# A change to a kernel

A Trainium2 kernel in raw Bass. Each change is traced through the code before it is run; then its result is given, and at the end why.

## The kernel

This version passes the check below. Parts that the changes do not touch are left out, as marked.

~~~python
from contextlib import ExitStack
import numpy as np
import concourse.bass as bass
from concourse import mybir
F32 = mybir.dt.float32
F32R = mybir.dt.float32r
U32 = mybir.dt.uint32
I32 = mybir.dt.int32
ALU = mybir.AluOpType
ACT = mybir.ActivationFunctionType
AX = mybir.AxisListType
P = 128
GRAPHS = 16
# ... lines 14 to 20 left out
EXPERTS = 8
HALVES = 2
TOP = 2
EPS = 1e-5
TILE = 256
TT = TILE // P
SLOTS = 4
FIRST = 5
RING = 2 * SLOTS
DENSE = 2
ROUTED = GRAPHS - DENSE
TILES = ROUTED * NODES * TOP // TILE + EXPERTS - 1
STREAMED = SLOTS * (GRAPHS - FIRST)
LAST = TILES - STREAMED
# ... lines 35 to 41 left out
TAKEN = SLOTS * TILE
# ... lines 43 to 48 left out
CONV_A = 3
# ... lines 50 to 52 left out
IH = CONV_B + TAPS_B
HH = IH + 6
CONV_S = HH + 3
# ... lines 56 to 68 stand in the diff
C_DU = C_TRI + P
C_DV = C_DU + 1
C_IOTA = C_DV + 1
C_BASE = C_IOTA + EXPERTS + 1
C_START = C_BASE + EXPERTS
C_TID = C_START + EXPERTS
# ... lines 75 to 85 stand in the diff
ROOT_MAGIC = 0x5F3759DF
ROUTER_GAP = 3
ROUTER_PRE = 12
# ... lines 89 to 96 left out
def constants():
    c = np.zeros((P, CCOLS), np.float32)
# ... lines 99 to 107 left out
    c[:, C_BASE:C_BASE + EXPERTS] = np.arange(EXPERTS) * REGION
    c[:, C_START:C_START + EXPERTS] = np.arange(EXPERTS) * REGION // P
    c[:, C_TID:C_TID + NT] = np.arange(P)[:, None] + P * np.arange(NT) - NODES
# ... lines 111 to 116 stand in the diff
    r[:, R_ID] = (TOKENS + np.arange(LAST * TILE)).astype(np.uint32).view(np.float32)
    return r
def gnn_moe(nc, x, adj_t, weights, vectors, consts, pads, routed, w_all, out):
# ... lines 120 to 122 left out
    with ExitStack() as ctx:
        def sb(name, shape, dt=F32):
            return ctx.enter_context(nc.sbuf_tensor(name, shape, dt))
        def bank(name):
            return ctx.enter_context(nc.psum_tensor(name, [P, 512], F32))
        def sem(name):
            return ctx.enter_context(nc.semaphore(name))
        with ExitStack() as early:
# ... lines 131 to 133 left out
            gates_raw = once("gates_raw", [P, 9 * P])
            w1_raw = once("w1_raw", [P, 16 * P])
            w_s = once("w_s", [P, EXPERTS, XCOLS], F32R)
# ... lines 137 to 143 stand in the diff
        ge = [sb(f"ge{i}", [P, HALVES, TILE]) for i in range(2)]
        pick_w = [sb(f"pick_w{i}", [P, TT, EXPERTS]) for i in range(4)]
        own_w = [sb(f"own_w{i}", [P, TT]) for i in range(4)]
        wd = [sb(f"wd{i}", [P, XCOLS], F32R) for i in range(DENSE_BUFFERS)]
        xd_h = [sb(f"xd_h{i}", [P, NODES], F32R) for i in range(DENSE)]
        xd_l = [sb(f"xd_l{i}", [P, NODES], F32R) for i in range(DENSE)]
        late_end = sb("late_end", [P, 512])
        w_hi = sb("w_hi", [P, SPLIT_BLOCKS * P], F32R)
        w_lo = sb("w_lo", [P, SPLIT_BLOCKS * P], F32R)
        vec = sb("vec", [P, VCOLS])
        dv = sb("dv", [P, 10])
        cst = sb("cst", [P, CCOLS])
        tri_r = sb("tri_r", [P, P], F32R)
# ... lines 157 to 195 left out
        x1_d = [sb(f"x1_d{i}", [P, NT, P]) for i in range(DENSE - 1)] + [x1]
        w_d = [sb(f"w_d{i}", [P, NT, EXPERTS]) for i in range(DENSE)]
        rows = [sb(f"row{i}", [P, NT, ROW]) for i in range(2)]
# ... lines 199 to 213 left out
        y_last = [tile[:, t, h * TILE:(h + 1) * TILE].rearrange("p (t d) -> p t d", t=TT)
                  for tile in (adj, ex) for t in range(NT) for h in range(NODES // TILE)]
        y_last += [x_ln[:, t:t + TT, :] for t in range(0, NT, TT)]
        y_last += [gh[:, 0:TILE].rearrange("p (t d) -> p t d", t=TT)]
        ids = sb("ids", [P, LAST, TT], U32)
# ... lines 219 to 247 left out
        LOGITS, RANKS, COUNTS = C2[:, 0:32], C2[:, 32:64], C2[:, 64:64 + EXPERTS]
        XT, HID, YO = (H1, G2), (H0, G0), (Y, G1)
        w_loaded, w_hi_done, w_lo_done = (
            {name: sem(f"{what}_{name}") for name in parts} for what in ("w_loaded", "w_hi", "w_lo"))
        vec_loaded, ident_loaded, cst_loaded = sem("vec_loaded"), sem("ident_loaded"), sem("cst_loaded")
        conv_summed = sem("conv_summed")
        zeroed, rows_set, ones_set, half_set = sem("zeroed"), sem("rows_set"), sem("ones_set"), sem("half_set")
        dv_step, dv_pow = sem("dv_step"), sem("dv_pow")
        w1_loaded, w2_loaded, w1_hi, w12_ready, w12_stored = map(
            sem, ("w1_loaded", "w2_loaded", "w1_hi", "w12_ready", "w12_stored"))
        beta_set, pe_br, br_set, pe_b1, b1_set = map(sem, ("beta_set", "pe_br", "br_set", "pe_b1", "b1_set"))
        pads_stored, add_begun = sem("pads_stored"), sem("add_begun")
        x_ln_loaded, x_res_loaded, adj_loaded, out_set = map(
            sem, ("x_ln_loaded", "x_res_loaded", "adj_loaded", "out_set"))
        rows_out = [sem(f"rows_out{i}") for i in range(2)]
        pe_xnT, pe_xT, pe_conv1, pe_s, pe_msg, pe_router, pe_dist, pe_rank, pe_conv2, pe_msgT = map(
            sem, ("pe_xnT", "pe_xT", "pe_conv1", "pe_s", "pe_msg", "pe_router", "pe_dist", "pe_rank",
                  "pe_conv2", "pe_msgT"))
        pe_conv_s = sem("pe_conv_s")
        pe_nmp, pe_r, pe_z, pe_hn, pe_n, pe_outT = map(sem, ("pe_nmp", "pe_r", "pe_z", "pe_hn", "pe_n", "pe_outT"))
        xnT_f32, xlT_f32, h1_f32, s_f32, msg_f32, msg_done, gap_tanh, uv_hi, exp_done = map(
            sem, ("xnT_f32", "xlT_f32", "h1_f32", "s_f32", "msg_f32", "msg_done", "gap_tanh", "uv_hi", "exp_done"))
        both_f32, xc_hi, nmp_hi, r_tanh, z_tanh, gh_f32, n_tanh = map(
            sem, ("both_f32", "xc_hi", "nmp_hi", "r_tanh", "z_tanh", "gh_f32", "n_tanh"))
        ln1_step, xl_ready, ln2_step, nb_done, xn_ready, x1_ready, rstd = map(
            sem, ("ln1_step", "xl_ready", "ln2_step", "nb_done", "xn_ready", "x1_ready", "rstd"))
        xlT_hi, xlT_split, odd_hi, odd_split = map(sem, ("xlT_hi", "xlT_split", "odd_hi", "odd_split"))
        rt_step, uv_split, a_prod, xc_pre, xc_split = map(
            sem, ("rt_step", "uv_split", "a_prod", "xc_pre", "xc_split"))
        diff_f32, diff_hi, diff_split = map(sem, ("diff_f32", "diff_hi", "diff_split"))
        nmp_split, gate_step, gru_step, xc_base = map(sem, ("nmp_split", "gate_step", "gru_step", "xc_base"))
        root_step = sem("root_step")
        tab_step, xd_hi, xd_split = map(sem, ("tab_step", "xd_hi", "xd_split"))
# ... lines 281 to 289 stand in the diff
            return w_lo[:, block * P:block * P + width]
        def is_graph(g, n):
            return isinstance(g, int) and g == n
        def flat(tile):
            return tile[:, :, :].rearrange("p t d -> p (t d)")
        def tile_of(g, j):
            n = SLOTS * (g - FIRST) + j
            return n, n % RING, 16 * (n // RING + 1)
        def x1_of(d):
            return x1 if d < ROUTED else x1_d[d - ROUTED]
        def router_first(d):
            return ROUTER_STEPS * min(d, ROUTED) + DENSE_STEPS * max(0, d - ROUTED)
        def last_items():
            dense = [(q, e, u, k) for k, (e, graphs) in enumerate(DENSE_LOADS) for q in graphs
                     for u in range(NODES // TILE)]
            m, n, k = STREAMED, STREAMED, FRONT
# ... lines 306 to 308 left out
            while n < STREAMED + LAST or k < len(dense):
                if n < STREAMED + LAST:
                    yield m, n, n % RING, 16 * (n // RING + 1)
                    m, n = m + 1, n + 1
                if n > STREAMED + SPACED or n == STREAMED + LAST:
# ... lines 314 to 316 left out
        items = list(last_items())
        number = {item[1]: item[0] for item in items if len(item) == 4}
        def bank_set(m):
            return 0 if m < STREAMED else m % 2
        def is_tile(item):
            return len(item) == 4
        def last_of_load(k):
            return max(item[0] for item in items if not is_tile(item) and item[4] == k)
        def loads_in_order():
            at = [(last_of_load(k - DENSE_BUFFERS), 1, k) for k in range(DENSE_BUFFERS, len(DENSE_LOADS))]
            at += [(number.get(n - AHEAD, STREAMED), 0, n) for n in range(STREAMED, STREAMED + LAST)]
            return [entry[1:] for entry in sorted(at)]
        def run(iteration):
            for g in range(GRAPHS):
                iteration(g, tail=g > 0, more=g < GRAPHS - 1, moe=g >= FIRST)
        block = ctx.enter_context(nc.Block())
        @block.sync
        def _(sp):
            def load(name):
                first, blocks, raw = parts[name]
                sp.dma_start(raw, weights[:, first * P:(first + blocks) * P]).then_inc(w_loaded[name], 16)
            sp.dma_start(x_ln[:], x_v[0]).then_inc(x_ln_loaded, 16)
            sp.dma_start(vec[:], vectors).then_inc(vec_loaded, 16)
            sp.dma_start(cst[:, 0:P], consts[:, 0:P]).then_inc(ident_loaded, 16)
            for name in ("first", "conv_a", "conv_b"):
                load(name)
            sp.dma_start(cst[:, P:], consts[:, P:]).then_inc(cst_loaded, 16)
            sp.dma_start(adj[:], adj_v[0]).then_inc(adj_loaded, 16)
            load("gates")
            sp.wait_ge(xl_ready, 1)
            sp.dma_start(x_ln[:], x_v[1]).then_inc(x_ln_loaded, 16)
# ... lines 348 to 353 stand in the diff
                sp.dma_start(xt[j][:], routed[bass.ds(at, TILE), :].rearrange("(t p) c -> p t c", p=P)).then_inc(
                    xt_in[j], 16)
                sp.dma_start(w_t[j][:].bitcast(F32), w_all[bass.ds(e, 1), :, :].rearrange("e p h -> p (e h)")).then_inc(
                    w_in[j], 16)
            def choice(table, i):
                at = sp.value_load(t_start[table][0:1, i:i + 1], min_val=0, max_val=DUMMY + (LAST - 1) * TILE)
                e = sp.value_load(t_expert[table][0:1, i:i + 1], min_val=0, max_val=EXPERTS - 1)
                return at, e
# ... lines 362 to 368 stand in the diff
            def iteration(g, tail, more, moe):
                d = g - 1
                def batch_load(of, j):
                    n, slot, loads = tile_of(of, j)
                    if n >= RING:
                        sp.wait_ge(added, 16 * TT * (n - RING + 1))
                    tile_loads(slot, *chosen[j])
                if g == 1:
                    sp.wait_ge(w12_ready, 2)
                    sp.dma_start(w_all.rearrange("e p h -> p e h"), w_s[:].bitcast(F32)).then_inc(w12_stored, 16)
                if moe:
                    sp.wait_ge(gru_step, 3 * d + 3)
                    batch_load(g, 2)
                if tail:
                    sp.wait_ge(x1_ready, d + 1)
                    if moe:
# ... lines 385 to 410 left out
            for k in range(DENSE_BUFFERS):
                dense_loads(k)
            sp.wait_ge(tab_step, TAB_STEPS * (ROUTED - 1 - TAB_FIRST) + LAST_STEPS)
            for e in range(EXPERTS):
                at = sp.value_load(t_pad[0:1, e:e + 1], min_val=e * REGION, max_val=e * REGION + TOKENS)
                sp.dma_start(routed[bass.ds(at, TILE), :], pads[0:TILE, :]).then_inc(pads_stored, 16)
# ... lines 417 to 419 left out
            def last_loads(n):
                at, e = choice(2, n - STREAMED)
                if n < STREAMED + LANDED:
                    sp.wait_ge(added, 16 * TT * (n - LANDED + 1))
                else:
# ... lines 425 to 431 stand in the diff
                if is_dense:
                    dense_loads(i)
                else:
                    last_loads(i)
            for q in range(DENSE):
                sp.wait_ge(y_done, max(item[0] for item in items if not is_tile(item) and item[1] == q) + 1)
                sp.dma_start(out_v[ROUTED + q], x1_d[q][:]).then_inc(out_set, 16)
            sp.wait_ge(out_set, 16 * (GRAPHS + 1))
            sp.wait_ge(added, 16 * TT * (STREAMED + LAST))
        @block.tensor
        def _(pe):
            ident = cst[:, C_ID:C_ID + P]
# ... lines 444 to 447 left out
            def transposes(psum, tile):
                for t in range(NT):
                    last = pe.transpose(psum[:, t * P:(t + 1) * P], tile[:, t * P:(t + 1) * P], ident)
                return last
            def row_transposes(psum, tile, blocks):
                for t in range(blocks):
                    last = pe.transpose(psum[:, t * P:(t + 1) * P], tile[:, t, 0:P], ident)
                return last
            def conv_sum(a, b):
                for i in range(a, b):
                    w = CONV_S + i if i < TAPS_B else CONV_A + i
                    last = product(C2[:, 0:HALF], w, cv_h[:, 2, i:i + HALF], cv_l[:, 2, i:i + HALF],
                                   start=(i == 0), stop=(i == TAPS_A - 1))
                if b == TAPS_A:
                    last.then_inc(pe_conv_s, 1)
            def conv_diff(a, b):
                for k in range(a, b):
                    h, i = divmod(k, TAPS_A)
                    last = product(C2[:, h * HALF:(h + 1) * HALF], CONV_A + k, cv_h[:, h, i:i + HALF],
                                   cv_l[:, h, i:i + HALF], start=(i == 0), stop=(k in (TAPS_A - 1, TAPS - 1)))
                if b == TAPS:
                    last.then_inc(pe_conv2, 1)
            def dist(j):
                pe.matmul(DIST[j][:], u_s[:, j * P:(j + 1) * P], v_s[:], start=True, stop=True).then_inc(pe_dist, 1)
            def turn(n, j, loads, s=0, free=1):
                pe.wait_ge(xt_in[j], loads)
                if n > 0:
                    pe.wait_ge(xT_split, n + 1 - free)
                row_transposes(XT[s], xt[j], TT).then_inc(pe_xtT, 1)
            def hidden_products(psum, w, x_h, x_l):
                for h in range(HALVES):
                    half = psum[:, h * TILE:(h + 1) * TILE]
                    pe.matmul(half, w[:, h * P:(h + 1) * P], x_h, start=True, stop=False)
                    pe.matmul(half, w[:, h * P:(h + 1) * P], x_l, start=False, stop=False)
                    last = pe.matmul(half, w[:, (2 + h) * P:(3 + h) * P], x_h, start=False, stop=True)
                last.then_inc(pe_h, 1)
            def hidden(n, j, loads, m=None):
                m = n if m is None else m
                pe.wait_ge(xT_split, n + 1)
                pe.wait_ge(w_in[j], loads)
                if m > 0:
                    pe.wait_ge(gelu_done, m if m <= STREAMED else m - 1)
                hidden_products(HID[bank_set(m)], w_t[j], xT_h[n % 2][:], xT_l[n % 2][:])
            def dense_hidden(m, q, e, u, k):
                pe.wait_ge(xd_split, q + 1)
                pe.wait_ge(wd_in[k % DENSE_BUFFERS], 16 * (k // DENSE_BUFFERS + 1))
                pe.wait_ge(gelu_done, m - 1)
# ... lines 495 to 513 stand in the diff
                    pe.wait_ge(nmp_split, g)
                product(G0[:], CONV1, xlT_h[:], xlT_l[:]).then_inc(pe_conv1, 1)
            def head(g):
                if not is_graph(g, 0):
                    pe.wait_ge(r_tanh, g)
                product(G2[:], SE, xlT_h[:], xlT_l[:]).then_inc(pe_s, 1)
                if not is_graph(g, 0):
                    pe.wait_ge(z_tanh, g)
                product(G1[:], MSG, xlT_h[:], xlT_l[:]).then_inc(pe_msg, 1)
            def iteration(g, tail, more, moe):
                d = g - 1
                def tile_a(j):
                    if moe:
# ... lines 527 to 537 stand in the diff
                        last = pe.matmul(H0[:, n:n + 1], w1_raw[:, n * P:(n + 1) * P], vec[:, V_BETA:V_BETA + 1],
                                         start=True, stop=True)
                    last.then_inc(pe_b1, 1)
                tile_a(0)
                if is_graph(g, 0):
# ... lines 543 to 556 left out
                if is_graph(g, 0):
# ... lines 558 to 561 left out
                if is_graph(g, 0):
                    pe.wait_ge(rows_set, 1)
                if is_graph(g, 1):
# ... lines 565 to 581 left out
                if is_graph(g, 0):
# ... lines 583 to 593 left out
                if tail:
                    pe.wait_ge(xnT_f32, d + 1)
                    pe.wait_ge(xc_pre, g + 1)
                    for t in range(NT):
                        last = pe.matmul(LOGITS[:, t * EXPERTS:(t + 1) * EXPERTS], xnT[:, t * P:(t + 1) * P], wr_g[:],
                                         start=True, stop=True)
                    last.then_inc(pe_router, 1)
                pe.wait_ge(gh_f32, g + 1)
                for j in range(NT):
                    pe.wait_ge(a_prod, NT * g + j + 1)
                    last = pe.matmul(G0[:], msg_t[:, j, :], ex[:, j, :], start=(j == 0), stop=(j == NT - 1))
                last.then_inc(pe_nmp, 1)
# ... lines 606 to 636 left out
            pe.matmul(H0[:, 16:16 + EXPERTS], beta_b[:], vec[:, V_WR:V_WR + EXPERTS], start=True,
# ... lines 638 to 645 left out
            idle(IDLE_CONV)
            run(iteration)
            g = GRAPHS - 1
# ... lines 649 to 655 stand in the diff
                if 0 <= i + 1 < len(items):
                    if is_tile(items[i + 1]):
                        m, n, j, loads = items[i + 1]
# ... lines 659 to 668 stand in the diff
                if i == AT_SUM:
                    pe.wait_ge(gru_step, 3 * g + 3)
                    transposes(M, gr).then_inc(pe_outT, 1)
# ... lines 672 to 674 left out
                if i == AT_ROUTE:
                    pe.wait_ge(xnT_f32, g + 1)
                    for t in range(NT):
                        last = pe.matmul(M[:, t * EXPERTS:(t + 1) * EXPERTS], xnT[:, t * P:(t + 1) * P], wr_g[:],
                                         start=True, stop=True)
                    last.then_inc(pe_router, 1)
        @block.scalar
        def _(act):
# ... lines 683 to 689 left out
            def turned(n, s=0, before=None):
                act.wait_ge(pe_xtT, n + 1)
                if n >= 2:
                    act.wait_ge(pe_h, n - 1 if before is None else before + 1)
                nc.scalar.copy(xT_h[n % 2][:], XT[s][:, 0:TILE]).then_inc(xT_hi, 1)
            def gelu(m, w):
                act.wait_ge(pe_h, m + 1)
                if m >= 2:
                    act.wait_ge(pe_y, m - 1)
                for h in range(HALVES):
# ... lines 700 to 711 stand in the diff
                    act.wait_ge(rows_out[d % 2], 16 * NT * TOP * (d // 2))
                else:
                    act.wait_ge(zeroed, 3)
                for t in range(NT):
                    last = nc.scalar.activation(rows[d % 2][:, t, 0:P], x1_of(d)[:, t, :], ACT.Identity, scale=rs[:, t:t + 1],
                                                bias=nb[:, t:t + 1])
                last.then_inc(xn_ready, 1)
# ... lines 719 to 724 left out
            def first(g):
                act.wait_ge(pe_conv1, g + 1)
                if not is_graph(g, 0):
                    act.wait_ge(diff_split, g)
                nc.scalar.activation(h1[:, PAD:PAD + NODES], G0[:], ACT.Relu, scale=dv[:, D_SC1:D_SC1 + 1],
                                     bias=dv[:, D_BI1:D_BI1 + 1]).then_inc(h1_f32, 1)
            def iteration(g, tail, more, moe):
                d = g - 1
                def tile_turned(j):
                    if (moe and (j < SLOTS or more)) or (g == FIRST - 1 and j == SLOTS):
                        turned(tile_of(g, j)[0])
                def tile_gelu(j):
                    if moe:
# ... lines 738 to 752 stand in the diff
                nc.scalar.copy(v_s[96:P, :], s_f[96:P, :]).then_inc(uv_hi, 1)
                tile_gelu(0)
                tile_turned(1)
                act.wait_ge(pe_msg, g + 1)
                nc.scalar.activation(msg_f, G1[:], ACT.Relu, bias=vec[:, V_BM:V_BM + 1]).then_inc(msg_f32, 1)
# ... lines 758 to 761 left out
                if is_graph(g, 0):
                    w_hi_part("gates")
                act.wait_ge(pe_conv_s, g + 1)
                if tail:
# ... lines 766 to 772 stand in the diff
                    act.wait_ge(pe_dist, NT * g + j + 1)
                    nc.scalar.activation(ex[:, j, :], DIST[j][:], ACT.Exp, scale=2.0).then_inc(exp_done, 1)
                if is_graph(g, 0):
                    act.wait_ge(w1_loaded, 16)
                    nc.scalar.activation(w_s[:, :, 0:2 * P], w1_raw[:].rearrange("p (e h) -> p e h", e=EXPERTS),
                                         ACT.Copy, scale=vec[:, V_GAMMA:V_GAMMA + 1]).then_inc(w1_hi, 1)
                tile_gelu(1)
# ... lines 780 to 786 stand in the diff
                act.wait_ge(pe_hn, g + 1)
                nc.scalar.activation(gh[:], G0[:], ACT.Identity, scale=0.5,
                                     bias=dv[:, D_N:D_N + 1]).then_inc(gh_f32, 1)
                if more:
                    turned_hi(g + 1)
                act.wait_ge(xc_pre, g + 1)
                nc.scalar.activation(xc_h[:], xc[:], ACT.Relu).then_inc(xc_hi, 1)
                tile_gelu(2)
# ... lines 795 to 801 stand in the diff
                nc.scalar.activation(tr[:], G2[:], ACT.Tanh, scale=0.5,
                                     bias=dv[:, D_R:D_R + 1]).then_inc(r_tanh, 1)
                act.wait_ge(pe_z, g + 1)
                nc.scalar.activation(tz[:], G1[:], ACT.Tanh, scale=0.5,
                                     bias=dv[:, D_Z:D_Z + 1]).then_inc(z_tanh, 1)
# ... lines 807 to 811 left out
                nc.scalar.activation(nn[:], tr[:], ACT.Tanh, bias=vec[:, V_IH + 2:V_IH + 3]).then_inc(n_tanh, 1)
# ... lines 813 to 818 left out
            first(0)
            w_hi_part("conv_s")
# ... lines 821 to 827 stand in the diff
                    turned(n, bank_set(m), number[n - 2] if n - 2 in number else n - 2)
                if i + 1 >= 0 and i + 1 < len(items):
                    item = items[i + 1]
                    if is_tile(item):
                        act.wait_ge(w_in[item[2]], item[3])
                        gelu(item[0], w_t[item[2]])
# ... lines 834 to 842 stand in the diff
                    act.wait_ge(pe_xnT, d + 1)
                    act.wait_ge(xd_split, DENSE - 1)
# ... lines 845 to 848 left out
        def _(pool):
            def add(n):
                j = n % RING
                pool.wait_ge(y_done, n + 1)
                if n > 0:
                    pool.wait_ge(added, 16 * TT * n)
                for t in range(TT):
                    nc.gpsimd.indirect_dma_start(
                        out=out, out_offset=bass.IndirectOffsetOnAxis(
                            ap=xt[j][:, t, R_ID:R_ID + 1].bitcast(U32), axis=0),
                        in_=y_t[j][:, t, :], in_offset=None, compute_op=ALU.add).then_inc(added, 16)
            run_starts = []
            def load_starts(a, b):
                for i in range(a, b):
                    run_starts.append(pool.value_load(t_run[0:1, i:i + 1], min_val=16 * TT * STREAMED,
                                                      max_val=16 * TT * (STREAMED + LAST)))
            def last_add(n, m):
                i = n - STREAMED
                pool.wait_ge(y_done, m + 1)
                pool.wait_ge(added, run_starts[i])
                pool.nop().then_inc(add_begun, 1)
                for t in range(TT):
                    nc.gpsimd.indirect_dma_start(
                        out=out, out_offset=bass.IndirectOffsetOnAxis(ap=ids[:, i, t:t + 1], axis=0),
                        in_=y_last[i][:, t, :], in_offset=None, compute_op=ALU.add).then_inc(added, 16)
            def iteration(g, tail, more, moe):
                d = g - 1
                def tile_add(j):
                    n = tile_of(g, 0)[0] + j
                    if moe and n >= 0:
# ... lines 879 to 884 left out
                if moe:
# ... lines 886 to 914 left out
            add(STREAMED - 1)
            pool.wait_ge(out_set, 16 * (ROUTED + 1))
            pool.wait_ge(pads_stored, 16 * (EXPERTS + 3))
            for item in items:
                if is_tile(item):
                    last_add(item[1], item[0])
        @block.vector
        def _(dve):
            def w_lo_part(name):
                first, blocks, raw = parts[name]
                cols = slice(first * P, (first + blocks) * P)
                dve.wait_ge(w_hi_done[name], 1)
                nc.vector.tensor_tensor(w_lo[:, cols], raw, w_hi[:, cols].bitcast(F32),
                                        ALU.subtract).then_inc(w_lo_done[name], 1)
            def split(src, dst_h, dst_l, hi_done, lo_done, g):
                nc.vector.tensor_copy(dst_h, src).then_inc(hi_done, 1)
                dve.wait_ge(hi_done, g + 1)
                nc.vector.tensor_tensor(dst_l, src, dst_h.bitcast(F32), ALU.subtract).then_inc(lo_done, 1)
            def stack(tile, src, pattern, a=0, b=P):
                return nc.vector.scalar_tensor_tensor(out=tile[a:b, :], in0=tile[a:b, :].bitcast(F32),
                                                      scalar=cst[a:b, pattern:pattern + 1], in1=src[a:b, :],
# ... lines 936 to 949 left out
            def statistics(src, which, step, g, scale, bias):
                for t in range(NT):
                    last = nc.vector.bn_stats(st[:, which, t, :], src[:, t, :])
                last.then_inc(step, 1)
                dve.wait_ge(step, 3 * g + 1)
                carry_wait()
                for t in range(NT):
                    last = nc.vector.bn_aggr(mv[:, which, t, :], st[:, which, t, :])
                last.then_inc(step, 1)
# ... lines 959 to 991 left out
            def normalize_x(graph):
                if graph == 0:
                    dve.wait_ge(rstd, 1)
                for t in range(NT):
                    last = nc.vector.tensor_scalar(xl[:, t, :], x_ln[:, t, :], mv[:, 1, t, 0:1],
                                                   rs[:, NT + t:NT + t + 1], ALU.subtract, ALU.mult)
                last.then_inc(xl_ready, 1)
            def split_lo(graph):
                dve.wait_ge(xlT_hi, graph + 1)
                nc.vector.tensor_tensor(xlT_l[:], M[:], xlT_h[:].bitcast(F32), ALU.subtract).then_inc(xlT_split, 1)
            def router_steps(d):
# ... lines 1003 to 1008 left out
                def choose(logits=LOGITS):
# ... lines 1010 to 1013 left out
                    for t in range(NT):
                        last = nc.vector.max(top[:, t, :], lg[:, t, :])
                    step(last)
                    step(nc.vector.tensor_tensor(gap[:], top[:, :, 0], top[:, :, 1], ALU.subtract), wait=False)
                    assert done[0] == ROUTER_GAP
                    for t in range(NT):
                        last = nc.vector.max_index(top_i[:, t, :], top[:, t, :], lg[:, t, :])
# ... lines 1021 to 1066 left out
            def table_steps(d, tiles, table):
# ... lines 1068 to 1078 left out
                def count():
                    step(nc.vector.tensor_scalar(t_c[:], COUNTS[0:1, :], float(TILE - 1) if every else 0.0, None,
                                                 ALU.add), wait=False)
                def tables(beside):
# ... lines 1083 to 1086 left out
                    steps = cst[0:1, C_STEP:C_STEP + tiles]
                    oh, ends = t_oh[:, 0:tiles, :], t_le[:, 0:tiles, :]
                    if every:
                        step(nc.vector.tensor_scalar(t_pad[:], t_c[:], -float(TILE - 1), None, ALU.add), wait=False)
                    step(nc.vector.tensor_scalar(t_q[:], t_c[:], -TILE, None, ALU.bitwise_and), beside=beside)
                    step(nc.vector.tensor_tensor(t_a[:], t_q[:], t_d[:], ALU.subtract), beside=beside)
                    step(nc.vector.tensor_tensor(t_tri[:], cst[0:1, C_TRI8:C_TRI8 + 64].rearrange(
                        "p (e f) -> p e f", f=EXPERTS), over(t_a[:], 1, [1, EXPERTS, EXPERTS]), ALU.mult), beside=beside)
                    step(nc.vector.tensor_reduce(t_cum[:], t_tri[:], AX.X, ALU.add), beside=beside)
                    step(nc.vector.tensor_tensor(t_z[:, 0:EXPERTS], t_q[:], t_cum[:], ALU.subtract), wait=False)
# ... lines 1097 to 1100 left out
                    step(nc.vector.tensor_tensor(oh, over(cst[0:1, C_IOTA:C_IOTA + EXPERTS + 1], 1, s_e1),
                                                 over(t_e[:, 0:tiles], 2, s_e1), ALU.is_equal), beside=beside)
                    if every:
                        step(nc.vector.tensor_tensor(t_f[:, 0:EXPERTS], t_cum[:], t_a[:], ALU.subtract), wait=False)
# ... lines 1105 to 1107 left out
                        step(nc.vector.tensor_scalar(t_run[:], t_r[:], 16 * TT / TILE, float(16 * TT * STREAMED), ALU.mult,
# ... lines 1109 to 1117 left out
                    step(nc.vector.tensor_tensor(t_tk[:], t_mc[:, 1:], t_mc[:, 0:EXPERTS], ALU.subtract), beside=beside)
# ... lines 1119 to 1128 left out
            def tile_lo(n, s=0):
                dve.wait_ge(xT_hi, n + 1)
                nc.vector.tensor_tensor(xT_l[n % 2][:], XT[s][:, 0:TILE], xT_h[n % 2][:].bitcast(F32),
                                        ALU.subtract).then_inc(xT_split, 1)
            def own_weight(n, j, loads):
                dve.wait_ge(w_in[j], loads)
                dve.wait_ge(xt_in[j], loads)
                nc.vector.tensor_tensor(pick_w[n % 4][:], xt[j][:, :, R_W:R_W + EXPERTS],
                                        over(w_t[j][:, X_OH:X_OH + EXPERTS].bitcast(F32), 1, [P, TT, EXPERTS]),
                                        ALU.mult).then_inc(own_step, 1)
                dve.wait_ge(own_step, n + 1)
                nc.vector.tensor_reduce(own_w[n % 4][:], pick_w[n % 4][:], AX.X, ALU.add).then_inc(own_done, 1)
            def take_places(n, j, loads):
                dve.wait_ge(xt_in[j], loads)
                nc.vector.tensor_copy(ids[:, n - STREAMED, :], xt[j][:, :, R_ID].bitcast(U32))
# ... lines 1144 to 1152 stand in the diff
                    dve.wait_ge(xn_ready, ROUTED + q + 1)
# ... lines 1154 to 1164 stand in the diff
                dve.wait_ge(xnT_f32, ROUTED + q + 1)
                nc.vector.tensor_copy(xd_h[q][:], xnT[:]).then_inc(xd_hi, 1)
                dve.wait_ge(xd_hi, q + 1)
                nc.vector.tensor_tensor(xd_l[q][:], xnT[:], xd_h[q][:].bitcast(F32), ALU.subtract).then_inc(xd_split, 1)
# ... lines 1169 to 1185 left out
            def differences(g):
                nc.vector.tensor_tensor(diff[:, 0, :], h1[:, 0:PADDED:2], h1[:, 1:PADDED:2], ALU.subtract)
                nc.vector.tensor_tensor(diff[:, 1, :], h1[:, 2:PADDED + 2:2], h1[:, 1:PADDED:2],
                                    ALU.subtract).then_inc(diff_f32, 1)
                dve.wait_ge(diff_f32, g + 1)
                split(diff[:], cv_h[:, 0:2, :], cv_l[:, 0:2, :], diff_hi, diff_split, g)
            def iteration(g, tail, more, moe):
# ... lines 1193 to 1197 left out
                if is_graph(g, 1):
                    dve.wait_ge(w1_hi, 1)
                    nc.vector.scalar_tensor_tensor(
                        out=w_s[:, :, 2 * P:4 * P], in0=w1_raw[:].rearrange("p (e h) -> p e h", e=EXPERTS),
                        scalar=vec[:, V_GAMMA:V_GAMMA + 1], in1=w_s[:, :, 0:2 * P].bitcast(F32), op0=ALU.mult,
                        op1=ALU.subtract).then_inc(w12_ready, 1)
                    dve.wait_ge(w2_loaded, 16)
                    dve.wait_ge(pe_b1, 1)
                    nc.vector.tensor_tensor(w_s[:, :, X_B1:X_B1 + HALVES].bitcast(F32),
# ... lines 1207 to 1213 stand in the diff
                def tile_split(j):
                    if (moe and (j < SLOTS or more)) or (g == FIRST - 1 and j == SLOTS):
                        tile_lo(tile_of(g, j)[0])
                def tile_own(j):
                    if moe:
                        own_weight(*tile_of(g, j))
                def tile_weigh(j):
                    n = tile_of(g, 0)[0] + j
                    if moe and n >= 0:
                        weigh(n)
                tile_split(1)
                if is_graph(g, 0):
                    dve.wait_ge(cst_loaded, 16)
                operands_lo(g)
                if is_graph(g, 0):
# ... lines 1229 to 1257 left out
                nc.vector.tensor_tensor(pairs, xlT[:].rearrange("p (m h) -> p m h", h=2),
                                        both.unsqueeze(2).broadcast_to([P, HALF, 2]), ALU.add).then_inc(xc_base, 1)
# ... lines 1260 to 1264 left out
                if more and not is_graph(g, GRAPHS - 2):
# ... lines 1266 to 1270 left out
                nc.vector.scalar_tensor_tensor(out=xc_l[:], in0=xc[:], scalar=0.0, in1=xc_h[:].bitcast(F32),
                                               op0=ALU.max, op1=ALU.subtract).then_inc(xc_split, 1)
# ... lines 1273 to 1277 left out
                nc.vector.tensor_tensor(nm_l, G0[:], nm_h.bitcast(F32), ALU.subtract).then_inc(nmp_split, 1)
# ... lines 1279 to 1305 left out
                nc.vector.tensor_tensor(gr[:], gr[:], tz[:], ALU.subtract).then_inc(gru_step, 1)
# ... lines 1307 to 1316 left out
            nc.vector.tensor_scalar(dv[:, D_P1:D_P2 + 1], vec[:, V_V1:V_V2 + 1], EPS, None, ALU.add).then_inc(dv_step, 1)
            statistics_x(0)
            nc.vector.tensor_tensor(dv[:, D_R:D_Z + 1], vec[:, V_IH:V_IH + 2], vec[:, V_HH:V_HH + 2],
                                    ALU.add).then_inc(dv_step, 1)
            nc.vector.tensor_copy(beta_b[:], vec[:, V_BETA:V_BETA + 1].broadcast_to([P, P])).then_inc(beta_set, 1)
            nc.vector.tensor_scalar(wr_g[:], vec[:, V_WR:V_WR + EXPERTS], vec[:, V_GAMMA:V_GAMMA + 1], None,
                                    ALU.mult).then_inc(beta_set, 1)
            nc.vector.tensor_scalar(dv[:, D_N:D_N + 1], vec[:, V_HH + 2:V_HH + 3], 0.5, None,
# ... lines 1325 to 1330 left out
            nc.vector.tensor_tensor(dv[:, D_SC1:D_SC2 + 1], vec[:, V_G1:V_G2 + 1], dv[:, D_P1:D_P2 + 1],
                                    ALU.mult).then_inc(dv_step, 1)
            dve.wait_ge(dv_step, 4)
            nc.vector.tensor_tensor(dv[:, D_BI1:D_BI2 + 1], vec[:, V_M1:V_M2 + 1], dv[:, D_SC1:D_SC2 + 1],
                                    ALU.mult).then_inc(dv_step, 1)
            dve.wait_ge(dv_step, 5)
            nc.vector.tensor_tensor(dv[:, D_BI1:D_BI2 + 1], vec[:, V_B1:V_B2 + 1], dv[:, D_BI1:D_BI2 + 1],
                                    ALU.subtract).then_inc(dv_step, 1)
# ... lines 1339 to 1354 left out
            for i in range(-2, len(items) + 1):
                if i + 2 < len(items) and is_tile(items[i + 2]):
                    m, n, j, loads = items[i + 2]
                    tile_lo(n, bank_set(m))
                    take_places(n, j, loads)
                    own_weight(n, j, loads)
                if i >= 1:
                    item = items[i - 1]
                    if is_tile(item):
                        weigh(item[1], item[0])
                    else:
                        half = (item[1], item[3])
                        dense_weigh(*item, sums.get(half))
                        sums[half] = item[0]
# ... lines 1369 to 1384 left out
def kernel(**inputs):
    import concourse.bacc as bacc
    from concourse.bass_utils import run_bass_kernel_spmd
    a = {k: np.asarray(v) for k, v in inputs.items()}
    g = {k.removeprefix("L0_gnn_"): v for k, v in a.items()}
    e = {k.removeprefix("L0_ffn_"): v for k, v in a.items()}
# ... lines 1391 to 1393 left out
    for row in S_ROWS:
        w[:, SE * P + row:SE * P + row + SPACE] = g["w_se"].T
    put(CONV1, g["conv1_w"][:, :, 0].T)
    put(MSG, g["w_msg"].T)
    for tap in range(TAPS):
        put((CONV_B if tap % 2 else CONV_A) + tap // 2, g["conv2_w"][:, :, tap].T)
    for gate in range(3):
        rows = slice(gate * P, (gate + 1) * P)
        put(IH + gate, g["w_ih"][rows, 0:P].T)
        put(IH + 3 + gate, g["w_ih"][rows, P:2 * P].T)
        put(HH + gate, g["w_hh"][rows].T)
    for n in range(EXPERTS):
        for h in range(HALVES):
# ... lines 1407 to 1412 stand in the diff
        v[:, col] = g[name]
    for gate in range(3):
# ... lines 1415 to 1418 left out
    for row in S_ROWS:
        v[row:row + SPACE, V_SE] = g["b_se"]
    for n in range(EXPERTS):
        for h in range(HALVES):
            v[:, V_EB1 + 2 * n + h] = e["b1"][n, h * P:(h + 1) * P]
# ... lines 1424 to 1430 stand in the diff
        "weights": w,
        "vectors": v,
# ... lines 1433 to 1436 left out
    args = [nc.dram_tensor(n, t.shape, F32, kind="ExternalInput").ap() for n, t in arrays.items()]
    routed = nc.dram_tensor("routed", (DUMMY + LAST * TILE, ROW), F32, kind="Internal").ap()
    w_all = nc.dram_tensor("w_all", (EXPERTS, P, XCOLS), F32, kind="Internal").ap()
    out = nc.dram_tensor("out", (TOKENS + LAST * TILE, P), F32, kind="ExternalOutput").ap()
    gnn_moe(nc, *args, routed, w_all, out)
    result = run_bass_kernel_spmd(nc, [arrays], core_ids=[0])
    return result.results[0]["out"][0:TOKENS].reshape(a["x"].shape)
~~~

## The check

Each version is built for the chip and then run in the instruction-level simulator with its race detector on. The run must end, and the outputs must be finite and agree with the reference within bounds. A version can fail by a data race, a semaphore race, a deadlock, NaN or inf, wrong values, a read of memory that it has not written, or a refusal by the build. The simulator fills memory that was never written with NaN and refuses most reads of bytes that still belong to an earlier tile.

## Change 1, to the kernel above

~~~diff
--- before.py
+++ after.py
@@ -56,13 +56,14 @@
 SPLIT_BLOCKS = CONV_S + TAPS_B
 W1 = HH + 3
 W2 = W1 + 16
-BLOCKS = W2 + 16
+B2_ROWS = W2 + 16
+BLOCKS = B2_ROWS + 1
 WCOLS = BLOCKS * P
 HALF = NODES // 2
 PADDED = NODES + 2 * PAD
 (V_G1, V_G2, V_V1, V_V2, V_B1, V_B2, V_M1, V_M2, V_IH, V_HH, V_GAMMA, V_BETA, V_SE, V_EB1, V_BR, V_BM,
- V_WR, V_EB2) = (0, 1, 2, 3, 4, 5, 6, 7, 8, 11, 14, 15, 16, 17, 33, 33 + EXPERTS, 34 + EXPERTS, 34 + 2 * EXPERTS)
-VCOLS = V_EB2 + EXPERTS
+ V_WR) = (0, 1, 2, 3, 4, 5, 6, 7, 8, 11, 14, 15, 16, 17, 33, 33 + EXPERTS, 34 + EXPERTS)
+VCOLS = V_WR + EXPERTS
 D_SC1, D_SC2, D_BI1, D_BI2, D_R, D_Z, D_P1, D_P2, D_N = range(9)
 C_ID = 0
 C_TRI = C_ID + P
@@ -75,11 +76,13 @@
 C_STEP = C_TID + NT
 C_TRI8 = C_STEP + LAST
 C_OH = C_TRI8 + EXPERTS * EXPERTS
-CCOLS = C_OH + EXPERTS * EXPERTS
+C_SEL = C_OH + EXPERTS * EXPERTS
+CCOLS = C_SEL + EXPERTS
+B2_LO = 32
 X_W2 = 4 * P
 X_B1 = X_W2 + 2 * P
-X_B2 = X_B1 + HALVES
-X_OH = X_B2 + 1
+X_SEL = X_B1 + HALVES
+X_OH = X_SEL + 1
 XCOLS = X_B1 + 16
 DENSE_BUFFERS = 3
 ROOT_STEPS = 3
@@ -111,6 +114,8 @@
     c[:, C_STEP:C_STEP + LAST] = np.arange(LAST) * TILE
     c[:, C_TRI8:C_TRI8 + 64] = np.tril(np.ones((8, 8))).reshape(-1)
     c[:, C_OH:C_OH + 64] = np.eye(8).reshape(-1)
+    for e in range(EXPERTS):
+        c[[e, B2_LO + e], C_SEL + e] = 1.0
     return c
 def pad_rows():
     r = np.zeros((LAST * TILE, ROW), np.float32)
@@ -137,7 +142,8 @@
             beta_b = once("beta_b", [P, P])
         xt = [sb(f"xt{i}", [P, TT, ROW]) for i in range(RING)]
         w_t = [sb(f"w_t{i}", [P, XCOLS], F32R) for i in range(RING)]
-        yT = [sb(f"yT{i}", [P, TILE]) for i in range(2)]
+        b2_raw = sb("b2_raw", [P, P])
+        b2_r = sb("b2_r", [P, TT, P], F32R)
         y_t = [sb(f"y_t{i}", [P, TT, P]) for i in range(RING)]
         xT_h = [sb(f"xT_h{i}", [P, TILE], F32R) for i in range(2)]
         xT_l = [sb(f"xT_l{i}", [P, TILE], F32R) for i in range(2)]
@@ -281,9 +287,9 @@
         wd_in = [sem(f"wd_in{i}") for i in range(DENSE_BUFFERS)]
         xt_in = [sem(f"xt_in{i}") for i in range(RING)]
         w_in = [sem(f"w_in{i}") for i in range(RING)]
-        pe_xtT, xT_hi, xT_split, pe_h, gelu_done, pe_y, yT_done, pe_yT, own_step, own_done, y_done, added = map(
-            sem, ("pe_xtT", "xT_hi", "xT_split", "pe_h", "gelu_done", "pe_y", "yT_done", "pe_yT", "own_step",
-                  "own_done", "y_done", "added"))
+        pe_xtT, xT_hi, xT_split, pe_h, gelu_done, pe_y, own_step, own_done, y_done, added = map(
+            sem, ("pe_xtT", "xT_hi", "xT_split", "pe_h", "gelu_done", "pe_y", "own_step", "own_done", "y_done", "added"))
+        b2_loaded, b2_step = sem("b2_loaded"), sem("b2_step")
         def hi(block, width=P):
             return w_hi[:, block * P:block * P + width]
         def lo(block, width=P):
@@ -348,6 +354,7 @@
             sp.dma_start(w1_raw[:], weights[:, W1 * P:(W1 + 16) * P]).then_inc(w1_loaded, 16)
             sp.dma_start(w_s[:, :, X_W2:X_W2 + 2 * P].bitcast(F32),
                          weights[:, W2 * P:(W2 + 16) * P].rearrange("p (e h) -> p e h", e=EXPERTS)).then_inc(w2_loaded, 16)
+            sp.dma_start(b2_raw[:], weights[:, B2_ROWS * P:(B2_ROWS + 1) * P]).then_inc(b2_loaded, 16)
             sp.dma_start(routed[DUMMY:DUMMY + TAKEN, :], pads[0:TAKEN, :]).then_inc(pads_stored, 16)
             sp.dma_start(out[TOKENS:TOKENS + TAKEN, :], pads[0:TAKEN, 0:P]).then_inc(out_set, 16)
             def tile_loads(j, at, e):
@@ -362,7 +369,6 @@
             def dense_loads(k):
                 if k >= DENSE_BUFFERS:
                     sp.wait_ge(pe_y, last_of_load(k - DENSE_BUFFERS) + 1)
-                    sp.wait_ge(yT_done, last_of_load(k - DENSE_BUFFERS) + 1)
                 e = DENSE_LOADS[k][0]
                 sp.dma_start(wd[k % DENSE_BUFFERS][:].bitcast(F32), w_all[e, :, :]).then_inc(
                     wd_in[k % DENSE_BUFFERS], 16)
@@ -425,7 +431,6 @@
                     sp.wait_ge(add_begun, n - LANDED - STREAMED + 1)
                 if n >= STREAMED + RING:
                     sp.wait_ge(pe_y, number[n - RING] + 1)
-                    sp.wait_ge(yT_done, number[n - RING] + 1)
                     sp.wait_ge(own_done, n - RING + 1)
                 tile_loads(n % RING, at, e)
             for is_dense, i in loads_in_order():
@@ -495,19 +500,18 @@
                 cols = slice(u * TILE, (u + 1) * TILE)
                 hidden_products(HID[bank_set(m)], wd[k % DENSE_BUFFERS], xd_h[q][:, cols], xd_l[q][:, cols])
             def second(m, w):
+                rows_of = YO[bank_set(m)][:, 0:TILE]
                 pe.wait_ge(gelu_done, m + 1)
                 if m > 0:
                     pe.wait_ge(y_done, m if m <= STREAMED else m - 1)
-                for h in range(HALVES):
-                    last = pe.matmul(YO[bank_set(m)][:, 0:TILE], w[:, X_W2 + h * P:X_W2 + (h + 1) * P].bitcast(F32),
-                                     ge[m % 2][:, h, :], start=(h == 0), stop=(h == HALVES - 1))
+                pe.matmul(rows_of, w[:, X_SEL:X_SEL + 1].broadcast_to([P, P]), b2_r[:, :, :].rearrange("p t d -> p (t d)"),
+                          start=True, stop=False)
+                for t in range(TT):
+                    for h in range(HALVES):
+                        last = pe.matmul(rows_of[:, t * P:(t + 1) * P], ge[m % 2][:, h, t * P:(t + 1) * P],
+                                         w[:, X_W2 + h * P:X_W2 + (h + 1) * P].bitcast(F32), start=False,
+                                         stop=(t == TT - 1 and h == HALVES - 1))
                 last.then_inc(pe_y, 1)
-            def back(m):
-                pe.wait_ge(yT_done, m + 1)
-                for t in range(TT):
-                    last = pe.transpose(YO[bank_set(m)][:, TILE + t * P:TILE + (t + 1) * P],
-                                        yT[m % 2][:, t * P:(t + 1) * P], ident)
-                last.then_inc(pe_yT, 1)
             def first(g):
                 pe.wait_ge(xlT_split, g + 1)
                 if not is_graph(g, 0):
@@ -527,11 +531,11 @@
                         hidden(*tile_of(g, j))
                     if (moe and (j < SLOTS - 1 or more)) or (g == FIRST - 1 and j == SLOTS - 1):
                         turn(*tile_of(g, j + 1))
-                    if moe and not is_graph(tile_of(g, j)[0], 0):
-                        back(tile_of(g, j)[0] - 1)
                 def tile_b(j):
                     if moe:
                         second(tile_of(g, j)[0], w_t[tile_of(g, j)[1]])
+                if is_graph(g, 2):
+                    pe.wait_ge(b2_step, 2)
                 if is_graph(g, 1):
                     pe.wait_ge(w1_loaded, 16)
                     for n in range(16):
@@ -649,7 +653,7 @@
             pe.wait_ge(nmp_split, GRAPHS)
             pe.wait_ge(r_tanh, GRAPHS)
             pe.wait_ge(z_tanh, GRAPHS)
-            for i in range(-2, len(items) + 1):
+            for i in range(-2, len(items)):
                 if i + 2 < len(items) and is_tile(items[i + 2]):
                     m, n, j, loads = items[i + 2]
                     turn(n, j, loads, bank_set(m), 1 + (n > STREAMED))
@@ -659,10 +663,6 @@
                         hidden(n, j, loads, m)
                     else:
                         dense_hidden(*items[i + 1])
-                if i == -1:
-                    back(STREAMED - 1)
-                if 0 <= i - 1:
-                    back(items[i - 1][0])
                 if 0 <= i < len(items):
                     item = items[i]
                     second(item[0], w_t[item[2]] if is_tile(item) else wd[item[4] % DENSE_BUFFERS])
@@ -700,12 +700,6 @@
                     last = nc.scalar.activation(ge[m % 2][:, h, :], HID[bank_set(m)][:, h * TILE:(h + 1) * TILE], ACT.Gelu,
                                                 bias=w[:, X_B1 + h:X_B1 + h + 1].bitcast(F32))
                 last.then_inc(gelu_done, 1)
-            def results(m, w):
-                act.wait_ge(pe_y, m + 1)
-                if m >= 2:
-                    act.wait_ge(pe_yT, m - 1)
-                nc.scalar.activation(yT[m % 2][:], YO[bank_set(m)][:, 0:TILE], ACT.Identity,
-                                     bias=w[:, X_B2:X_B2 + 1].bitcast(F32)).then_inc(yT_done, 1)
             def normalized_rows(d):
                 act.wait_ge(nb_done, d + 1)
                 if d > 1:
@@ -738,15 +732,10 @@
                         n, slot, loads = tile_of(g, j)
                         act.wait_ge(w_in[slot], loads)
                         gelu(n, w_t[slot])
-                def tile_results(j):
-                    n = tile_of(g, 0)[0] + j
-                    if moe and n >= 0:
-                        results(n, w_t[n % RING])
                 act.wait_ge(pe_s, g + 1)
                 nc.scalar.activation(s_f[0:64, :], G2[0:64, :], ACT.Identity, bias=vec[0:64, V_SE:V_SE + 1])
                 nc.scalar.activation(s_f[64:P, :], G2[64:P, :], ACT.Square,
                                      bias=vec[64:P, V_SE:V_SE + 1]).then_inc(s_f32, 1)
-                tile_results(-1)
                 act.wait_ge(s_f32, g + 1)
                 nc.scalar.copy(u_s[0:96, :], s_f[0:96, :])
                 nc.scalar.copy(v_s[0:64, :], s_f[0:64, :])
@@ -766,7 +755,6 @@
                     act.wait_ge(gru_step, 3 * d + 3)
                 nc.scalar.activation(both, C2[:, 0:HALF], ACT.Identity, scale=dv[:, D_SC2:D_SC2 + 1],
                                      bias=dv[:, D_BI2:D_BI2 + 1]).then_inc(both_f32, 1)
-                tile_results(0)
                 act.wait_ge(pe_msgT, g + 1)
                 nc.scalar.copy(flat(msg_t), M[:]).then_inc(msg_done, 1)
                 for j in range(NT):
@@ -780,7 +768,6 @@
                 tile_turned(2)
                 if tail:
                     normalized_rows(d)
-                tile_results(1)
                 if tail:
                     act.wait_ge(pe_xnT, d + 1)
                     nc.scalar.copy(xnT[:], G0[:]).then_inc(xnT_f32, 1)
@@ -795,7 +782,6 @@
                 tile_turned(3)
                 act.wait_ge(pe_nmp, g + 1)
                 nc.scalar.copy(nm_h, G0[:]).then_inc(nmp_hi, 1)
-                tile_results(2)
                 if tail:
                     gap_weights(d)
                 act.wait_ge(pe_r, g + 1)
@@ -821,7 +807,6 @@
             w_hi_part("conv_b")
             run(iteration)
             d = GRAPHS - 1
-            results(STREAMED - 1, w_t[(STREAMED - 1) % RING])
             for i in range(-2, len(items)):
                 if i + 2 < len(items) and is_tile(items[i + 2]):
                     m, n, j, loads = items[i + 2]
@@ -834,9 +819,6 @@
                     else:
                         act.wait_ge(wd_in[item[4] % DENSE_BUFFERS], 16 * (item[4] // DENSE_BUFFERS + 1))
                         gelu(item[0], wd[item[4] % DENSE_BUFFERS])
-                if i >= 0:
-                    item = items[i]
-                    results(item[0], w_t[item[2]] if is_tile(item) else wd[item[4] % DENSE_BUFFERS])
                 if i == AT_ROWS:
                     normalized_rows(d)
                 if i == AT_NORM:
@@ -1144,9 +1126,9 @@
             def weigh(n, m=None):
                 m = n if m is None else m
                 y = y_t[n % RING][:] if n < STREAMED else y_last[n - STREAMED]
-                dve.wait_ge(pe_yT, m + 1)
+                dve.wait_ge(pe_y, m + 1)
                 dve.wait_ge(own_done, n + 1)
-                nc.vector.tensor_tensor(y, YO[bank_set(m)][:, TILE:2 * TILE].rearrange("p (t d) -> p t d", t=TT),
+                nc.vector.tensor_tensor(y, YO[bank_set(m)][:, 0:TILE].rearrange("p (t d) -> p t d", t=TT),
                                         over(own_w[n % 4][:], 2, [P, TT, P]), ALU.mult).then_inc(y_done, 1)
             def dense_weigh(m, q, e, u, k, before):
                 if before is None:
@@ -1154,11 +1136,11 @@
                     dve.wait_ge(rt_step, router_first(ROUTED + q + 1))
                 else:
                     dve.wait_ge(y_done, before + 1)
-                dve.wait_ge(pe_yT, m + 1)
+                dve.wait_ge(pe_y, m + 1)
                 for i in range(TT):
                     t = u * TT + i
                     last = nc.vector.scalar_tensor_tensor(
-                        out=x1_d[q][:, t, :], in0=YO[bank_set(m)][:, TILE + i * P:TILE + (i + 1) * P],
+                        out=x1_d[q][:, t, :], in0=YO[bank_set(m)][:, i * P:(i + 1) * P],
                         scalar=w_d[q][:, t, e:e + 1], in1=x1_d[q][:, t, :], op0=ALU.mult, op1=ALU.add)
                 last.then_inc(y_done, 1)
             def dense_split(q):
@@ -1207,7 +1189,13 @@
                                             H0[:, 0:16].rearrange("p (e h) -> p e h", h=HALVES),
                                             vec[:, V_EB1:V_EB1 + 16].rearrange("p (e h) -> p e h", h=HALVES),
                                             ALU.add).then_inc(b1_set, 1)
-                    nc.vector.tensor_copy(w_s[:, :, X_B2].bitcast(F32), vec[:, V_EB2:V_EB2 + EXPERTS])
+                    nc.vector.tensor_copy(w_s[:, :, X_SEL].bitcast(F32), cst[:, C_SEL:C_SEL + EXPERTS])
+                    dve.wait_ge(b2_loaded, 16)
+                    nc.vector.tensor_copy(b2_r[:], b2_raw[:].unsqueeze(1).broadcast_to([P, TT, P])).then_inc(b2_step, 1)
+                    dve.wait_ge(b2_step, 1)
+                    low = slice(B2_LO, 2 * B2_LO)
+                    nc.vector.tensor_tensor(b2_r[low, :, :], b2_raw[low, :].unsqueeze(1).broadcast_to([B2_LO, TT, P]),
+                                            b2_r[low, :, :].bitcast(F32), ALU.subtract).then_inc(b2_step, 1)
                     nc.vector.tensor_copy(w_s[:, :, X_OH:X_OH + EXPERTS].bitcast(F32),
                                           cst[:, C_OH:C_OH + 64].rearrange("p (e f) -> p e f", f=EXPERTS))
                     nc.vector.memset(w_s[:, :, X_OH + EXPERTS:].bitcast(F32), 0.0).then_inc(w12_ready, 1)
@@ -1407,6 +1395,8 @@
             half = slice(h * P, (h + 1) * P)
             put(W1 + 2 * n + h, e["W1"][n][:, half])
             put(W2 + 2 * n + h, e["W2"][n][half, :])
+    for row in (0, B2_LO):
+        w[row:row + EXPERTS, B2_ROWS * P:(B2_ROWS + 1) * P] = e["b2"]
     v = np.zeros((P, VCOLS), np.float32)
     for col, name in ((V_G1, "bn1_g"), (V_G2, "bn2_g"), (V_V1, "bn1_v"), (V_V2, "bn2_v"), (V_B1, "bn1_b"),
                       (V_B2, "bn2_b"), (V_M1, "bn1_m"), (V_M2, "bn2_m")):
@@ -1424,7 +1414,6 @@
     v[:, V_BR:V_BR + EXPERTS] = e["br"]
     v[:, V_BM] = g["b_msg"]
     v[:, V_WR:V_WR + EXPERTS] = e["Wr"]
-    v[:, V_EB2:V_EB2 + EXPERTS] = e["b2"].T
     arrays = {
         "x": np.ascontiguousarray(a["x"]),
         "adj_t": np.ascontiguousarray(a["adj"].transpose(0, 2, 1)),
~~~

### Trace

1. The hunks in order.
- Constants: `B2_ROWS` adds weight block `W2 + 16`. `V_EB2` goes (vec 8 columns narrower). `C_SEL` adds 8 columns to cst. `X_B2` becomes `X_SEL`, with `XCOLS` unchanged.
- `constants()`: selector ones at rows e and 32+e.
- Allocation: the two `yT` go; `b2_raw` [P,P] and `b2_r` [P,2,P] F32R take their place, between `w_t` and `y_t`.
- Semaphores: `yT_done` and `pe_yT` go; `b2_loaded` and `b2_step` come.
- sync: one load into `b2_raw`; two `yT_done` waits go.
- tensor: `second` writes token-major rows with a bias matmul; `back` goes; there is a `b2_step` wait at g=2; the last loop is one trip shorter.
- scalar: `results` and all its calls go.
- vector: `weigh` and `dense_weigh` wait on `pe_y` and read columns 0:256. At g=1 `X_SEL`, `b2_r` and its low part are written.
- host: `b2` is put at rows 0..7 and 32..39.

2. Arithmetic of the bias. The stationary operand is column `X_SEL` repeated 128 times, so out[m, n] = b2_r[e, n] + b2_r[32+e, n]. Rows 0..7 hold the rounded b2. Rows 32..39 hold `b2_raw` minus the rounded value. The sum is b2 for either token block. All other rows have a selector of zero, and `w` on the host starts from an array that `put` fills; rows outside the two groups should be finite (the array's creation is left out). The value is right.

3. Arithmetic of the product. `ge[m % 2][:, h, t*P:(t+1)*P]` is [hidden, 128 tokens] and W2's half is [hidden, 128 features], both read as F32. The output is [tokens, features] in 128 columns, which is the layout that `weigh` reads as (t d). Width 256 fp32 = 1 KiB, inside one bank.

4. Does the group survive the written bits? The Trainium skill's PSUM page says that a first matmul clears the bank's bits and sets those of its columns. The F32R matmul covers columns 0:256 with `start=True`, and the four later ones use `start=False` inside those columns. Each therefore accumulates on the bias. No second group opens in the bank before `pe_y`.

5. Reuse of Y and G1. For m=1, `second` waits `y_done >= 1`, so weigh(0) has read. For m=44, bank 0, it waits 44, so weigh(43) has read. For m=45, bank G1, it waits 44, and `z_tanh` at GRAPHS was awaited before the loop. For m=46, Y again, it waits 45, which covers item 44. Columns 0:256 are held exactly until `y_done`.

6. Waits removed with `results` and `back`. `yT_done` protected `w[:, X_B2]` and `yT`, and neither is read by ScalarE now. `w_t` and `wd` are read by gelu (before `gelu_done`, before `pe_y`) and by PE (`pe_y`), and `w_t` also by VectorE (`own_done`). The SP waits on `pe_y` and `own_done` remain. `gelu(m)` still waits `pe_y >= m-1` for `ge`. Each remaining wait of `weigh` is implied by what it waited on before, so no new cycle arises. The dropped last PE trip held only `back`.

7. Order of `b2_r` on its writer. The tensor_copy increments `b2_step` to 1, the DVE waits for 1, then the subtraction reads and writes partitions 32:64, where all operands start at quadrant 1. It raises `b2_step` to 2, and PE waits 2 at g=2, before the first `second` at g=5. `X_SEL` is written before the final `w12_ready` increment on the same queue. Its cst columns come with `cst[:, P:]`, awaited in graph 0.

8. Which bytes do `b2_raw` and `b2_r` occupy? The allocation is a stack. `gates_raw`, `w1_raw`, `w_s` and `beta_b` are made by `once` inside `with ExitStack() as early:`. The line `xt = [sb(...)]` is outdented, so the early context has closed and those bytes are free again. `xt`, `w_t` and what follows are laid over them. That was harmless for `yT`, whose first write came with the routed tiles from graph 5, long after `w_s` was stored. The new tensors are used from start-up.

9. The offsets, from the base of the early region, per partition. `xt`: 8 * 2 * ROW * 4 = 64*ROW; a row holds 128 features, 8 weights and an id, so ROW is at least 137, giving at least 8768 bytes. `w_t`: 8 * 784 * 4 = 25088. With ROW 137 and counting the sizes alone, `b2_raw` is at 33856..34368 and `b2_r` at 34368..35392. Early side: X bytes for the unprinted raws, then `gates_raw` 4608, `w1_raw` 8192, `w_s` 8 * 784 * 4 = 25088, `beta_b` 512. `w_s` covers X+12800 to X+37888. The early region reaches at least X+38400, so both tensors lie within it for any ROW up to 181.

10. Does X move them off live data? For X from 0 up to 21056, `b2_raw` and `b2_r` lie wholly in `w_s`. A larger X puts them over `w1_raw`, `gates_raw` or the convolution raws, all loaded and read in the first graphs. The size X is left out, but every case meets a live tensor.

11. What orders the accesses? SP issues the load of `w1_raw`, then the load into `w_s[:, :, X_W2:...]`, then directly `sp.dma_start(b2_raw[:], ...)`, with no wait between. The Trainium skill's DMA page says that DMAs on one queue complete in no order and only the completion semaphore orders them. If the bytes are W1 columns of `w_s`, ScalarE's `w_s[:, :, 0:2 * P]` copy waits only for `w1_loaded`, and the DVE residual only for `w1_hi`; neither waits `b2_loaded`. For X=5120, as an example, `b2_raw` is by this count at w_s offset 15936, which is expert 5 columns 64..191: the ScalarE write against the DMA.

12. Consequences beyond the race. At g=1 the DVE writes 1024 bytes of `b2_r` before `w12_ready` reaches 2, over w_s contents that SP then stores to `w_all`, so an expert's weights would be damaged as well. The store DMA reads only afterwards, but what it reads is already overwritten. Conversely `b2_raw` may hold weight data when the DVE reads it.

13. Remaining operand: the zero-step F32R stationary read. The Trainium skill's stated column-step range for fast weight load includes 0, but it does not otherwise rule on this operand. Memory shrinks by 512 bytes, so space is not at issue.

14. Ranking. The earliest fault is the start-up DMA into `b2_raw`, whose bytes are still owned by live early tensors, with no ordering against their loads, writes and reads. It holds for every possible X. Damaged values would follow, but the race detector should report first. The forecast is a data race on SBUF.

Verdict before the run: it fails with a data race (chance of passing: 6 in 100).

### Result

The version failed with a data race.

~~~text
RaceCondition: Single-core race (core 0)
WRITE(w_s) without proper synchronization with prior op WRITE(b2_raw) that updates b2_loaded to 16, but this WRITE only waited on b2_loaded >= 0. The prior op is SDMA packets on HWDGE queue of SP (qSPDynamicHW) engines 0,1,2,3,4,5,6,7,8,9,10,11,12,13,14,15 (#12 on engine 0).
Prior Instruction I-65 :  SP DMACopy out=[dt.float32@b2_raw_set:[[128, 128], [1, 128]]] in=[dt.float32@weights_set+7808:[[7936, 128], [1, 128]]] queue=qSPDynamicHW mode=Copy oob_is_err=True cce_op=AluOpType.bypass single_packet=False ant_dge_precooked=True  update:S[b2_loaded]+=16
Current Instruction I-6871 : ACT Activation wait:S[w1_loaded]>=16 out=[dt.float32r@w_s_set:[[6272, 128], [784, 8], [1, 256]]] in=[dt.float32@w1_raw_set:[[2048, 128], [1, 2048]], 0, dt.float32@vec_set+14:[[50, 128], [1, 1]], 0] func=ActivationFunctionType.Copy  update:S[w1_hi]++1
~~~

## Trying a fix

Steps 8 to 11 found this fault. The message's prior I-65 is the SP load of `b2_raw`; current I-6871, `ACT.Copy` into `w_s`, waits only `w1_loaded` >= 16. Both new tensors need bytes outside the early region, so both move after persistent `cst`; a wait would leave the overlap.

~~~diff
--- before.py
+++ after.py
@@ -143,6 +143,4 @@
         xt = [sb(f"xt{i}", [P, TT, ROW]) for i in range(RING)]
         w_t = [sb(f"w_t{i}", [P, XCOLS], F32R) for i in range(RING)]
-        b2_raw = sb("b2_raw", [P, P])
-        b2_r = sb("b2_r", [P, TT, P], F32R)
         y_t = [sb(f"y_t{i}", [P, TT, P]) for i in range(RING)]
         xT_h = [sb(f"xT_h{i}", [P, TILE], F32R) for i in range(2)]
@@ -160,4 +158,6 @@
         dv = sb("dv", [P, 10])
         cst = sb("cst", [P, CCOLS])
+        b2_raw = sb("b2_raw", [P, P])
+        b2_r = sb("b2_r", [P, TT, P], F32R)
         tri_r = sb("tri_r", [P, P], F32R)
         ones_r = sb("ones_r", [P, P], F32R)
~~~

The two tensors get bytes that no early tensor holds, and the total does not grow. The risk is that `y_t` through `cst` slide down by 1536 bytes. The late tensors still end near 70176, against X+38400 for the early ones, so `w_hi` stays clear unless the unprinted raws exceed about 31 KiB. `y_t` and `ge` already lay over dead `w_s`. A hidden fault in the mixed F32R and F32 accumulation, or in an order that `results` supplied, weighs more. Chance of passing: 77 in 100.

The patched version passed the check.

The pass confirms, in the simulator, that the moved buffers meet no live early tensor; the patched version was not run on a chip. It cures the fault, adds no wait and keeps the whole change. The forecast guessed at left-out lines: 70176 takes ROW as 137 and NODES as 512, and both X and "`y_t` and `ge` already lay over dead `w_s`" rest on unprinted sizes. No other buffer needs the same move in the printed lines.

## Why change 1 failed

The rule comes from the code: a tensor made after the `early` stack closes can be laid over the bytes of the early tensors, and where it is, it may be touched only once the early tensors on those bytes are dead. Tensors allocated far enough along, such as `cst`, lie past that region and may be used from start-up. The `yT` buffers kept to that, with their first write in graph 5. `b2_raw` took their place and broke it.

A chip would be harmed. By the code, whichever write lands last destroys the other's data. The skill page on DMA lets only the completion semaphore show that a load has landed.

The trace in hindsight. The forecast before the first run was right. Steps 8 to 11 decided it: allocation after the early stack, start-up use, and no `b2_loaded` wait before the ScalarE write. Step 11 names the reported pair.

Step 9 rests on left-out lines: ROW = 137 is a lower bound taken from the row's contents, and X is unknown. Its sums recount: 8768 + 25088 = 33856, and the early region reaches at least X + 38400. Step 10's "every case meets a live tensor" leans on the same lines. The reported instruction writes columns 0:256 of each expert in `w_s`, where the X = 5120 example also puts the overlap.

The damage in step 12, `b2_r` written over `w_s` before the store, was not shown by a run, since the race was reported first. The patched version lacks it, as `b2_r` lies behind `cst`. Its pass also bears out, for the simulator, steps 2 to 7 and the repeated-column operand of step 13.

To carry over. When a change adds a buffer that is used at start-up to a kernel that reuses the bytes of a closed allocation stack, check that its bytes meet no early tensor that is still live. When buffers are also removed there, check that what remains still carries later tensors past the early region.
